# A change to a kernel

A Trainium2 kernel in raw Bass. Each change is traced through the code before it is run; then its result is given, and at the end why.

## The inputs

From the reference program:

~~~python
kernel_name = 'mk_flamingo_gated_d1_seqx_r8_256cd6'
~~~

The reference program's inputs, by name, type and shape:

~~~text
x: float32 [8, 256, 128]
ctx_512: float32 [8, 256, 64]
g_xattn: float32 [1]
g_ffn: float32 [1]
L0_xattn_Wk: float32 [128, 128]
L0_xattn_bk: float32 [128]
L0_xattn_Wq: float32 [128, 128]
L0_xattn_bq: float32 [128]
L0_xattn_Wv: float32 [128, 128]
L0_xattn_bv: float32 [128]
L0_xattn_Wck: float32 [64, 128]
L0_xattn_bck: float32 [128]
L0_xattn_Wcq: float32 [128, 128]
L0_xattn_bcq: float32 [128]
L0_xattn_Wcv: float32 [64, 128]
L0_xattn_bcv: float32 [128]
L0_xattn_Wp: float32 [128, 128]
L0_xattn_bp: float32 [128]
L0_ffn_w1: float32 [8, 512, 128]
L0_ffn_w2: float32 [8, 128, 256]
L0_ffn_router_w: float32 [8, 128]
~~~

## The kernel

This version passes the check below. Parts that the changes do not touch are left out, as marked.

~~~python
from contextlib import ExitStack
import concourse.bass as bass
from concourse import mybir
F32 = mybir.dt.float32
F32R = mybir.dt.float32r
BF16 = mybir.dt.bfloat16
ALU = mybir.AluOpType
ACT = mybir.ActivationFunctionType
AX_X = mybir.AxisListType.X
P = 128
NB, T, C = 8, 256, 128
CC = 64
H, D = 16, 8
QT = T // P
NTILE = NB * QT
STEPS = 8
GH = 4
# ... lines 18 to 27 stand in the diff
CHUNK = 512
# ... lines 29 to 35 stand in the diff
        def sb(name, shape, dt=F32):
            return attention.enter_context(nc.sbuf_tensor(name, shape, dt))
        def sem(name):
            return es.enter_context(nc.semaphore(name))
        x_all = kept("x_all", [P, NTILE, C])
        tgate = kept("tgate", [P, 2])
# ... lines 42 to 53 stand in the diff
        wv_sb = sb("wv_sb", [P, C])
        wcv_sb = sb("wcv_sb", [CC, C])
        wp_sb = sb("wp_sb", [P, C])
        bvp_sb = sb("bvp_sb", [P, 3, C])
        gate_sb = sb("gate_sb", [P, 2])
# ... lines 59 to 65 stand in the diff
        ctxT = sb("ctxT", [CC, T])
        stats = sb("stats", [P, QT, 6])
        meanvar = sb("meanvar", [P, QT, 2])
        vareps = sb("vareps", [P, QT])
        rstd = sb("rstd", [P, QT])
        part = sb("part", [P, 4, 3, T], BF16)
# ... lines 72 to 75 left out
        mparts = sb("mparts", [P, 2, QT, 3, GH], BF16)
        mrows = sb("mrows", [3 * GH, 2, T], BF16)
        probs = sb("probs", [P, 2 * GH, 2 * T])
        o_sb = sb("o_sb", [P, 2, 2 * T])
        rden = sb("rden", [P, 2, QT, GH])
        ynorm = sb("ynorm", [P, 2, QT, GH, D])
# ... lines 82 to 89 stand in the diff
        bank_o = psum[:, 4, :]
# ... lines 91 to 97 stand in the diff
        ln_step = sem("ln_step")
        rooted = sem("rooted")
        front_filled = sem("front_filled")
# ... lines 101 to 106 stand in the diff
        msplit = sem("msplit")
        m_turned = sem("m_turned")
        m_copied = sem("m_copied")
        m_placed = [sem("m_placed0"), sem("m_placed1")]
        shifted = sem("shifted")
        exped = sem("exped")
        weighed = sem("weighed")
        o_copied = sem("o_copied")
        o_turned = sem("o_turned")
# ... lines 116 to 137 stand in the diff
                    nc.tensor.matmul(a[:, 0:P], identb[:, :], mask_qk[:, :], start=False, stop=True)
                    nc.tensor.matmul(a[:, P:P + T], q[:, P:T], k[:, :], start=True, stop=True)
                    mm = nc.tensor.matmul(a[:, T:T + P], identb[:, :], mask_qk[:, :], start=False, stop=True,
                                          skip_group_check=True)
                else:
                    nc.tensor.matmul(a[:, 0:T], q[:, 0:P], k[:, :], start=True, stop=True)
                    mm = nc.tensor.matmul(a[:, T:2 * T], q[:, P:T], k[:, :], start=True, stop=True)
                mm.then_inc(scored, 1)
                yield
        def pe_shifted(pe, b, par, s):
            attn, h0 = group(s)
            for j in range(GH):
                if j == 0:
                    pe.wait_ge(m_placed[s % 2], 16 * (b * 4 + s // 2 + 1))
                u = (b * STEPS + s) * GH + j
# ... lines 153 to 159 stand in the diff
                    nc.tensor.matmul(s_b[:, 0:P], identb[:, :], mask_kq[:, :], start=False, stop=True,
                                     skip_group_check=True)
                    nc.tensor.matmul(s_b[:, T:T + P], k[:, P:T], q[:, P:T], start=True, stop=False)
                    mm = nc.tensor.matmul(s_b[:, T:T + P], identb[:, :], mask_kq[:, :], start=False, stop=True)
                else:
                    nc.tensor.matmul(s_b[:, 0:T], k[:, 0:P], q[:, :], start=True, stop=True)
                    mm = nc.tensor.matmul(s_b[:, T:2 * T], k[:, P:T], q[:, :], start=True, stop=True)
                mm.then_inc(shifted, 1)
                yield
        def pe_weigh(pe, b, par, s):
            attn, h0 = group(s)
            g = b * STEPS + s
            pe.wait_ge(exped, GH * (g + 1))
# ... lines 173 to 176 left out
            for key_tile in range(2):
                for j in range(GH):
                    first = key_tile == 0
                    skip = P if attn == 0 and not first else 0
                    pr = probs[:, GH * (s % 2) + j, T * key_tile:T * (key_tile + 1) - skip]
                    mm = nc.tensor.matmul(bank_o[QUAD * j:QUAD * (j + 1), T * attn + skip:T * (attn + 1)],
                                          vext[:, par, attn, key_tile, h0 + j, :], pr, start=first,
                                          stop=True, skip_group_check=True)
            mm.then_inc(weighed, 1)
        def pe_turn_max(pe, b, s):
# ... lines 187 to 190 left out
            for t in range(QT):
                mm = nc.tensor.transpose(bank_m[0:3 * GH, P * t:P * (t + 1)],
                                         mparts[:, s % 2, t, :, :].rearrange("p c h -> p (c h)"), identb[:, :])
            mm.then_inc(m_turned, 1)
        def pe_turn_out(pe, b, r):
# ... lines 196 to 201 left out
            for n in range(4):
                mm = nc.tensor.transpose(bank_t[:, P * n:P * (n + 1)], o_sb[:, r % 2, P * n:P * (n + 1)],
                                         ident[:, :])
            mm.then_inc(o_turned, 1)
        def pe_turn_y(pe, b):
            pe.wait_ge(normed, 3 * 4 * (b + 1))
            for t in range(QT):
                mm = nc.tensor.transpose(bank_t[:, P * t:P * (t + 1)], y_sb[:, t, :], ident[:, :])
            mm.then_inc(y_turned, 1)
        def pe_project(pe, b):
            pe.wait_ge(y_copied, b + 1)
            for t in range(QT):
                mm = nc.tensor.matmul(bank_t[:, P * t:P * (t + 1)], yT[:, P * t:P * (t + 1)], wp_sb[:, :],
                                      start=True, stop=True)
            mm.then_inc(projected, 1)
        def pe_front(pe, b, par, item):
            if item == 0:
                if not (isinstance(b, int) and b == 0):
                    pe.wait_ge(front_dve, 10 * b)
                pe.wait_ge(ln_step, 7 * (b + 1))
                for t in range(QT):
                    mm = nc.tensor.transpose(bank_f[:, P * t:P * (t + 1)], xn[:, t, :], ident[:, :])
            elif item in (1, 2, 5):
                if item == 1:
                    pe.wait_ge(front_act, 6 * b + 1)
                elif item == 2:
                    pe.wait_ge(front_dve, 10 * b + 1)
                else:
                    pe.wait_ge(front_dve, 10 * b + 5)
                mm = nc.tensor.matmul(bank_f[:, 0:T], wqk_sb[:, {1: 0, 2: 1, 5: 2}[item], :], xnT[:, :],
                                      start=True, stop=True)
            elif item == 3:
                pe.wait_ge(front_dve, 10 * b + 3)
                if isinstance(b, int):
                    pe.wait_ge(ctx_loaded[par], 16 * (b // 2 + 1))
                else:
                    pe.wait_ge(ctx_loaded[par], 8 * (b - par) + 16)
                pe.nop(nofuse=True)
                for t in range(QT):
                    mm = nc.tensor.transpose(bank_f[0:CC, P * t:P * (t + 1)], ctx_sb[:, par, t, :], ident[:, :])
            elif item == 4:
                pe.wait_ge(front_act, 6 * b + 4)
                mm = nc.tensor.matmul(bank_f[:, 0:T], wck_sb[:, :], ctxT[:, :], start=True, stop=True)
            else:
                pe.wait_ge(front_dve, 10 * b + (7 if item == 6 else 9))
                src, w = (xnT, wv_sb) if item == 6 else (ctxT, wcv_sb)
                for t in range(QT):
                    mm = nc.tensor.matmul(bank_f[:, P * t:P * (t + 1)], src[:, P * t:P * (t + 1)], w[:, :],
                                          start=True, stop=True)
            mm.then_inc(front_filled, 1)
        def later(b, par, s, by):
            return (b, par, s + by) if s + by < STEPS else (b + 1, 1 - par, s + by - STEPS)
        def pe_batch(pe, b, par, first=False, last=False):
            for s in range(STEPS):
                ahead = None if last and s + LEAD >= STEPS else pe_scores(pe, *later(b, par, s, LEAD))
                shift = pe_shifted(pe, b, par, s)
                for j in range(GH):
# ... lines 259 to 262 left out
                    if j == 0:
                        if s == 2 and not first:
                            pe_project(pe, b - 1)
                        if s > 0:
# ... lines 267 to 274 stand in the diff
                            pe_turn_max(pe, tb, ts)
                        if s == 1 and not first:
                            pe_turn_y(pe, b - 1)
                        if s % 2 == 0 and s > 0:
# ... lines 279 to 286 stand in the diff
            for t in range(QT):
                nc.vector.bn_stats(stats[:, t, :], x_all[:, QT * b + t, :]).then_inc(ln_step, 1)
            for t in range(QT):
                dve.wait_ge(ln_step, 7 * b + 1 + t)
                dve.nop(nofuse=True)
# ... lines 292 to 295 left out
            for t in range(QT):
                nc.vector.tensor_scalar(xn[:, t, :], x_all[:, QT * b + t, :], meanvar[:, t, 0:1], rstd[:, t:t + 1],
                                        ALU.subtract, ALU.mult).then_inc(ln_step, 1)
        def dve_max(dve, b, s):
            attn, _ = group(s)
            for j in range(GH):
                g = b * STEPS + s
                dve.wait_ge(scored, GH * g + j + 1)
# ... lines 304 to 314 left out
        def dve_front(dve, b, par, item):
            if item in (1, 2, 4, 5):
                n = {1: Q, 2: K, 4: KC, 5: QC}[item]
                dve.wait_ge(front_act, 6 * b + {1: 2, 2: 3, 4: 5, 5: 6}[item])
                step = 10 * b + {1: 0, 2: 2, 4: 4, 5: 6}[item]
                nc.vector.scalar_tensor_tensor(out=resid[:, n, :], in0=bank_f[:, 0:T], scalar=bqk_sb[:, n:n + 1],
                                               in1=part[:, n, 0, :], op0=ALU.add, op1=ALU.subtract)\
                    .then_inc(front_dve, 1)
                dve.wait_ge(front_dve, step + 1)
                nc.vector.tensor_copy(part[:, n, 1, :], resid[:, n, :]).then_inc(front_dve, 1)
            elif item in (6, 7):
                dve.wait_ge(front_filled, 8 * b + item + 1)
                if not (isinstance(b, int) and b < 2):
                    dve.wait_ge(weighed, STEPS * (b - 1))
                attn = item - 6
                nc.vector.tensor_tensor(
                    vext[:, par, attn, :, :, 0:D],
                    bank_f[:, 0:T].rearrange("p (t h d) -> p t h d", t=QT, d=D),
                    bvp_sb[:, attn, :].rearrange("p (h d) -> p h d", d=D).unsqueeze(1).to_broadcast([P, QT, H, D]),
                    ALU.add).then_inc(front_dve, 1)
        def dve_norm_out(dve, b, r):
# ... lines 336 to 338 left out
            nc.vector.reciprocal(rden[:, :, :, :], t[:, :, :, :, D]).then_inc(normed, 1)
# ... lines 340 to 360 left out
        def dve_batch(dve, b, par, first=False, last=False):
            for s in range(STEPS):
# ... lines 363 to 365 left out
                if not (last and s + LEAD >= STEPS):
                    ab, _, a_s = later(b, par, s, LEAD)
                    ahead = dve_max(dve, ab, a_s)
# ... lines 369 to 376 stand in the diff
                        if s % 2 == 0 and s > 0:
# ... lines 378 to 385 stand in the diff
            g = b * STEPS + s
            for j in range(GH):
                act.wait_ge(shifted, GH * g + j + 1)
                if j == 0 and not (isinstance(g, int) and g < 2):
# ... lines 390 to 393 left out
        def act_front(act, b, item):
            if item > 5:
                return
            act.wait_ge(front_filled, 8 * b + item + 1)
            if item == 0:
                nc.scalar.copy(xnT[:, :], bank_f[:, 0:T]).then_inc(front_act, 1)
            elif item == 3:
                nc.scalar.copy(ctxT[:, :], bank_f[0:CC, 0:T]).then_inc(front_act, 1)
# ... lines 402 to 408 stand in the diff
            g = b * STEPS + s
            act.wait_ge(m_turned, g + 1)
            if not (isinstance(g, int) and g < 2):
                act.wait_ge(m_placed[s % 2], 16 * (b * 4 + s // 2))
            nc.scalar.copy(mrows[:, s % 2, :], bank_m[0:3 * GH, 0:T]).then_inc(m_copied, 1)
        def act_copy_out(act, b, r):
            act.wait_ge(weighed, b * STEPS + 2 * r + 2)
# ... lines 416 to 418 left out
        def act_copy_y(act, b):
            act.wait_ge(y_turned, b + 1)
            nc.scalar.copy(yT[:, :], bank_t[:, 0:T]).then_inc(y_copied, 1)
        def act_batch(act, b, par, first=False, last=False):
            for s in range(STEPS):
                e = act_exp(act, b, s)
                for j in range(GH):
                    next(e)
                    if j == 1:
                        if s % 2 == 0 and s > 0:
# ... lines 429 to 444 stand in the diff
            mp = mparts[:, s % 2]
            pool.wait_ge(maxed, GH * (g + 1))
            pool.nop(nofuse=True)
            nc.gpsimd.tensor_scalar(negmax[:, :, :], rowmax[:, s % 4], -1.0, None, ALU.mult).then_inc(msplit, 1)
# ... lines 449 to 462 left out
        def pool_low(pool, b, n):
            pool.wait_ge(front_dve, 10 * b + 2 * n + 2)
            nc.gpsimd.tensor_tensor(part[:, n, 2, :], resid[:, n, :], part[:, n, 1, :], ALU.subtract)\
                .then_inc(low_done, 1)
        def pool_root(pool, b):
# ... lines 468 to 479 stand in the diff
                if s == 0 and not last:
                    pool_root(pool, b + 1)
                if not last and 2 <= s <= 5:
                    pool_low(pool, b + 1, s - 2)
                if not (last and s + LEAD >= STEPS):
# ... lines 485 to 487 left out
                    pool_weights(pool, b)
        def sp_place_max(sp, b, par, s):
            attn, h0 = group(s)
# ... lines 491 to 513 stand in the diff
                    if not first:
# ... lines 515 to 538 stand in the diff
                run(eng, 2 * i + 1, 1)
                run(eng, 2 * i + 2, 0)
            run(eng, NB - 1, 1, last=True)
        with nc.Block() as block:
            @block.sync
            def _(sp):
# ... lines 545 to 563 stand in the diff
                n = 0
                for m, fill in ((ident, 0.0), (identb, 0.0), (mask_qk, 0.0), (mask_kq, 0.0)):
                    nc.gpsimd.memset(m[:, :], fill).then_inc(const_pool, 1)
                nc.gpsimd.memset(minus_half[:, :], -0.5).then_inc(const_pool, 1)
                pool.wait_ge(const_pool, 5)
                for m in (ident, identb):
                    nc.gpsimd.affine_select(out=m[:, :], in_=m[:, :], compare_op=ALU.not_equal, fill=1.0, base=0,
                                            pattern=[[-1, P]], channel_multiplier=1).then_inc(const_pool, 1)
                nc.gpsimd.affine_select(out=mask_qk[:, :], in_=mask_qk[:, :], compare_op=ALU.is_ge, fill=MASKED,
# ... lines 573 to 588 stand in the diff
                for s in range(TURN):
                    act_copy_max(act, 0, s)
                batches(act, act_batch)
                act_copy_out(act, NB - 1, 3)
# ... lines 593 to 607 stand in the diff
                    dve_front(dve, 0, 0, item)
                for s in range(LEAD):
                    for _step in dve_max(dve, 0, s):
                        pass
                batches(dve, dve_batch)
                dve_norm_out(dve, NB - 1, 3)
                dve_residual(dve, NB - 1)
# ... lines 615 to 622 stand in the diff
                    for _step in pe_scores(pe, 0, 0, s):
                        pass
                    if s > 0:
                        pe_turn_max(pe, 0, s - 1)
                batches(pe, pe_batch)
                pe_weigh(pe, NB - 1, 1, STEPS - 1)
                pe_turn_out(pe, NB - 1, 3)
# ... lines 630 to 638 stand in the diff
    def sem(name):
        return es.enter_context(nc.semaphore(name))
    NTOK = NB * T
    xn2 = sb("xn2", [P, CT, C])
# ... lines 643 to 661 left out
    comb_t = sb("comb_t", [3 * NE, NTOK], BF16)
    pick = sb("pick", [3 * NE, NE, P], BF16)
    silu = sb("silu", [P, IT, CHUNK])
    gated = sb("gated", [P, IT, CHUNK])
    y = sb("y", [P, 2, IT, CHUNK])
    y_hi = sb("y_hi", [P, 2, IT, CHUNK], F32R)
    y_lo = sb("y_lo", [P, 2, IT, CHUNK], F32R)
# ... lines 669 to 678 stand in the diff
    routed, shifted_logits, expo_done, route_step = sem("routed"), sem("shifted_logits"), sem("expo_done"), sem("route_step")
    comb_step, comb_turned, comb_copied = sem("comb_step"), sem("comb_turned"), sem("comb_copied")
    comb_spread, comb_read = sem("comb_spread"), sem("comb_read")
    gate_ready, gate_read = sem("gate_ready"), sem("gate_read")
    up_ready, up_read = sem("up_ready"), sem("up_read")
    y_ready, y_rounded, y_split = sem("y_ready"), sem("y_rounded"), sem("y_split")
    gated_done = sem("gated_done")
    down_done = sem("down_done")
    out_ready, out_copied, out_turned, out_added, stored = (
        sem("out_ready"), sem("out_copied"), sem("out_turned"), sem("out_added"), sem("stored"))
    ROUTE = 12
    NORM = 2 * CT + 1 + CT
    with nc.Block() as block:
        @block.gpsimd
        def _(pool):
            nc.gpsimd.memset(pick[:, :, :], 0.0).then_inc(consts, 1)
# ... lines 695 to 704 left out
            with pool.Fori(0, NCHUNK) as c:
                pool.wait_ge(norm_step, NORM * c + 2 * CT + 1)
                nc.gpsimd.tensor_tensor(rstd2[:, :], vareps2[:, :], minus_half[:, :], ALU.pow).then_inc(rooted2, 1)
# ... lines 708 to 712 left out
            pool.nop().then_inc(y_split, 4)
            with pool.Fori(0, NCHUNK) as c:
                for e in range(NE):
                    for k in range(IT):
# ... lines 717 to 719 left out
                        nc.gpsimd.tensor_tensor(y_lo[:, e % 2, k, :], y[:, e % 2, k, :],
                                                y_hi[:, e % 2, k, :].bitcast(F32), ALU.subtract).then_inc(y_split, 1)
        @block.scalar
        def _(act):
            with act.Fori(0, NCHUNK) as c:
                act.wait_ge(x_turned, c + 1)
                nc.scalar.copy(x_hi[:, bass.ds(c * CHUNK, CHUNK)], bank_turn).then_inc(x_rounded, 1)
                act.wait_ge(shifted_logits, c + 1)
                nc.scalar.activation(expo[:, :, :], logit[:, :, :], ACT.Exp).then_inc(expo_done, 1)
            act.nop().then_inc(gate_read, 2)
            act.nop().then_inc(out_copied, 1)
# ... lines 731 to 751 left out
        def _(dve):
            dve.wait_ge(consts, 6)
            with dve.Fori(0, NCHUNK) as c:
# ... lines 755 to 763 left out
                for t in range(CT):
                    nc.vector.tensor_scalar(xn2[:, t, :], x_all[:, CT * c + t, :], meanvar2[:, t, 0:1],
                                            rstd2[:, t:t + 1], ALU.subtract, ALU.mult).then_inc(norm_step, 1)
# ... lines 767 to 773 left out
                nc.vector.tensor_tensor(logit[:, :, :], r, top[:, :].unsqueeze(2).to_broadcast([P, CT, NE]),
                                        ALU.subtract).then_inc(shifted_logits, 1)
# ... lines 776 to 807 left out
                nc.vector.tensor_copy(combparts[:, :, 1, :], combres[:, :, :]).then_inc(comb_step, 1)
                dve.wait_ge(comb_step, 2 * c + 1)
                nc.vector.tensor_tensor(combparts[:, :, 2, :], combres[:, :, :], combparts[:, :, 1, :],
# ... lines 811 to 819 stand in the diff
                    for k in range(IT):
                        n = (c * NE + e) * IT + k
                        dve.wait_ge(up_ready, n + 1)
                        dve.wait_ge(gate_read, n + 3)
                        nc.vector.tensor_tensor(gated[:, k, :], silu[:, k, :], bank_up[k], ALU.mult)\
                            .then_inc(up_read, 1)
# ... lines 826 to 832 stand in the diff
                dve.wait_ge(out_turned, c + 2)
                for t in range(CT):
                    op = nc.vector.scalar_tensor_tensor(out=x_all[:, CT * c + t, :], in0=bank_turn[:, P * t:P * (t + 1)],
                                                        scalar=tgate[:, 1:2], in1=x_all[:, CT * c + t, :],
                                                        op0=ALU.mult, op1=ALU.add)
                op.then_inc(out_added, 1)
        @block.tensor
        def _(pe):
            with pe.Fori(0, NCHUNK) as c:
                pe.wait_ge(norm_step, NORM * (c + 1))
                for t in range(CT):
                    mm = nc.tensor.transpose(bank_turn[:, P * t:P * (t + 1)], xn2[:, t, :], ident[:, :])
                mm.then_inc(x_turned, 1)
                pe.wait_ge(x_copied, c + 1)
                for t in range(CT):
                    mm = nc.tensor.matmul(bank_route[:, NE * t:NE * (t + 1)], x_t[:, P * t:P * (t + 1)], rw_sb[:, :],
                                          start=True, stop=True)
                mm.then_inc(routed, 1)
# ... lines 851 to 857 stand in the diff
            pe.wait_ge(x_split, NCHUNK)
            pe.nop().then_inc(down_done, 4)
            pe.nop().then_inc(out_turned, 1)
            with pe.Fori(0, NCHUNK) as c:
                tok = bass.ds(c * CHUNK, CHUNK)
                def up(e, k):
                    n = (c * NE + e) * IT + k
                    for bank, col, read, ready in ((bank_gate[k], P * k, gate_read, gate_ready),
                                                   (bank_up[k], INTER + P * k, up_read, up_ready)):
                        pe.wait_ge(read, n + 1)
                        for i, (w, xx) in enumerate(((w_hi, x_hi), (w_hi, x_lo), (w_lo, x_hi))):
                            mm = nc.tensor.matmul(bank, w[:, e, col:col + P], xx[:, tok], start=i == 0, stop=i == 2)
                        mm.then_inc(ready, 1)
                def down(e, k):
                    n = (c * NE + e) * IT + k
# ... lines 873 to 886 stand in the diff
                        if e > 0:
                            down(e - 1, k)
                for k in range(IT):
                    down(NE - 1, k)
                pe.wait_ge(down_done, (c + 1) * NE * IT + 4)
# ... lines 892 to 894 left out
                for t in range(CT):
                    mm = nc.tensor.transpose(bank_turn[:, P * t:P * (t + 1)], out_t[:, P * t:P * (t + 1)], ident[:, :])
                mm.then_inc(out_turned, 1)
        @block.sync
        def _(sp):
            with sp.Fori(0, NCHUNK) as c:
                sp.wait_ge(out_added, c + 2)
                sp.nop(nofuse=True)
                sp.dma_start(out[:, bass.ds(c * CT, CT), :], x_all[:, bass.ds(c * CT, CT), :]).then_inc(stored, 16)
            sp.wait_ge(stored, 16 * NCHUNK)
def kernel(**inputs):
    import numpy as np
    from concourse import bacc
    from concourse.bass_utils import run_bass_kernel_spmd
# ... lines 909 to 915 stand in the diff
        "x": np.ascontiguousarray(a("x").reshape(NTILE, P, C).transpose(1, 0, 2)),
        "ctx_in": np.ascontiguousarray(tiles(a("ctx_512")).transpose(0, 2, 1, 3)),
        "gates": np.concatenate([a("g_xattn"), a("g_ffn")]),
        "wqk": np.ascontiguousarray(np.stack([turned(a(x + n)) for n in ("Wq", "Wk", "Wcq")], 1)),
        "wck": turned(a(x + "Wck")),
# ... lines 921 to 933 stand in the diff
    return r.results[0]["out"].transpose(1, 0, 2).reshape(NB, T, C)
~~~

## The check

Each version is built for the chip and then run in the instruction-level simulator with its race detector on. The run must end, and the outputs must be finite and agree with the reference within bounds. A version can fail by a data race, a semaphore race, a deadlock, NaN or inf, wrong values, a read of memory that it has not written, or a refusal by the build. The simulator fills memory that was never written with NaN and refuses most reads of bytes that still belong to an earlier tile.

## Change 1, to the kernel above

~~~diff
--- before.py
+++ after.py
@@ -18,10 +18,11 @@
 QUAD = P // GH
 SCALE = float(D) ** -0.5
 MASKED = -1e30
+BF16_ONES = 0x3F803F80
 EPS = 1e-5
-PRODUCTS = [(0, 0), (0, 1), (0, 2), (1, 0), (1, 1), (2, 0)]
-HEAD_ROWS = len(PRODUCTS) * D
-ROWS = 2 * HEAD_ROWS
+NP = 3
+PART_ROWS = NP * D
+ROWS = 96
 MROWS = ROWS + 3
 Q, K, KC, QC = range(4)
 NE, INTER, TOPK = 8, 256, 2
@@ -29,7 +30,8 @@
 NCHUNK = NB * T // CHUNK
 CT = CHUNK // P
 IT = INTER // P
-def gated_attention_experts(nc, x, ctx_in, gates, wqk, wck, bqk, wv, wcv, wp, bvp, w1t, w2t, rwt, out):
+WCOLS = 2 * INTER + IT * C
+def gated_attention_experts(nc, x, ctx_in, gates, wqk, wck, bqk, wv, wcv, wp, bvp, w12t, rwt, scratch, out):
     with ExitStack() as es, ExitStack() as attention:
         def kept(name, shape, dt=F32):
             return es.enter_context(nc.sbuf_tensor(name, shape, dt))
@@ -42,12 +44,11 @@
         ident = kept("ident", [P, P])
         identb = kept("identb", [P, P], BF16)
         minus_half = kept("minus_half", [P, CT])
-        w1_hi = kept("w1_hi", [P, NE, 2 * INTER], F32R)
-        w1_lo = kept("w1_lo", [P, NE, 2 * INTER], F32R)
-        w2_hi = kept("w2_hi", [P, NE, IT, C], F32R)
-        w2_lo = kept("w2_lo", [P, NE, IT, C], F32R)
+        w_hi = kept("w_hi", [P, NE, WCOLS], F32R)
+        w_lo = kept("w_lo", [P, NE, WCOLS], F32R)
         rw_sb = kept("rw_sb", [P, NE])
         ctx_sb = sb("ctx_sb", [P, 2, QT, CC])
+        w_stage = sb("w_stage", [P, WCOLS])
         wqk_sb = sb("wqk_sb", [P, 3, C])
         wck_sb = sb("wck_sb", [CC, C])
         bqk_sb = sb("bqk_sb", [P, 4])
@@ -59,7 +60,7 @@
         mask_qk = sb("mask_qk", [P, P], BF16)
         mask_kq = sb("mask_kq", [P, P], BF16)
         qstack = sb("qstack", [MROWS, 2, 2, H, T], BF16)
-        kstack = sb("kstack", [MROWS, 2, 2, H // 2, T], BF16)
+        kstack = sb("kstack", [MROWS, 2, 2, H, T], BF16)
         vext = sb("vext", [P, 2, 2, QT, H, QUAD])
         xn = sb("xn", [P, QT, C])
         xnT = sb("xnT", [P, T])
@@ -82,8 +83,6 @@
         y_sb = sb("y_sb", [P, QT, C])
         yT = sb("yT", [P, T])
         proj_b = sb("proj_b", [P, QT, C])
-        w1_sb = sb("w1_sb", [P, NE, 2 * INTER])
-        w2_sb = sb("w2_sb", [P, NE, IT, C])
         psum = es.enter_context(nc.psum_tensor("psum", [P, 8, 512], F32))
         bank_a = [psum[:, 0, :], psum[:, 1, :]]
         bank_b = [psum[:, 2, :], psum[:, 3, :]]
@@ -91,7 +90,7 @@
         bank_t = psum[:, 5, :]
         bank_f = psum[:, 6, :]
         bank_m = psum[:, 7, :].bitcast(BF16)
-        w_in, x_in, moe_in = sem("w_in"), sem("x_in"), sem("moe_in")
+        w_in, x_in = sem("w_in"), sem("x_in")
         ctx_loaded = [sem("ctx_loaded0"), sem("ctx_loaded1")]
         const_pool, const_dve = sem("const_pool"), sem("const_dve")
         gate_done = sem("gate_done")
@@ -101,6 +100,7 @@
         front_act = sem("front_act")
         front_dve = sem("front_dve")
         low_done = sem("low_done")
+        parts_out = [sem(f"parts_out{n}") for n in range(4)]
         stacked = [sem(f"stacked{n}") for n in range(4)]
         scored = sem("scored")
         maxed = sem("maxed")
@@ -116,22 +116,24 @@
         normed = sem("normed")
         y_turned, y_copied, projected = sem("y_turned"), sem("y_copied"), sem("projected")
         x1_step = sem("x1_step")
+        w_staged = sem("w_staged")
         w_hi_done, w_lo_done = sem("w_hi_done"), sem("w_lo_done")
         def group(s):
             return s % 2, GH * (s // 2)
         LEAD, TURN = 3, 2
+        FRONT_SLOTS = [(0, 3), (1, 1), (1, 3), (2, 1), (2, 3), (3, 1), (3, 3), (4, 1)]
         def pe_scores(pe, b, par, s):
             attn, h0 = group(s)
             for j in range(GH):
                 if s == attn and j == 0:
-                    pe.wait_ge(stacked[QC if attn else Q], 16 * 2 * len(PRODUCTS) * (b + 1))
-                    pe.wait_ge(stacked[KC if attn else K], 16 * 2 * len(PRODUCTS) * (b + 1))
+                    pe.wait_ge(stacked[QC if attn else Q], 16 * NP * (b + 1))
+                    pe.wait_ge(stacked[KC if attn else K], 16 * (b + 1))
                 yield
                 u = (b * STEPS + s) * GH + j
                 if not (isinstance(u, int) and u < 2):
                     pe.wait_ge(maxed, u - 1)
                 q = qstack[0:ROWS, par, attn, h0 + j, :]
-                k = kstack[0:ROWS, par, attn, (h0 + j) % (H // 2), :]
+                k = kstack[0:ROWS, par, attn, h0 + j, :]
                 a = bank_a[j % 2]
                 if attn == 0:
                     nc.tensor.matmul(a[:, 0:P], q[:, 0:P], k[:, 0:P], start=True, stop=False)
@@ -153,7 +155,7 @@
                 if not (isinstance(u, int) and u < 2):
                     pe.wait_ge(exped, u - 1)
                 q = qstack[0:MROWS, par, attn, h0 + j, :]
-                k = kstack[0:MROWS, par, attn, (h0 + j) % (H // 2), :]
+                k = kstack[0:MROWS, par, attn, h0 + j, :]
                 s_b = bank_b[j % 2]
                 if attn == 0:
                     nc.tensor.matmul(s_b[:, 0:T], k[:, 0:P], q[:, :], start=True, stop=True)
@@ -267,8 +269,8 @@
                             pe_weigh(pe, b, par, s - 1)
                         elif not first:
                             pe_weigh(pe, b - 1, 1 - par, STEPS - 1)
-                    if j == 1 and not last and 1 <= s <= 4:
-                        pe_front(pe, b + 1, 1 - par, 2 * s - 2)
+                    if not last and (s, j) in FRONT_SLOTS:
+                        pe_front(pe, b + 1, 1 - par, FRONT_SLOTS.index((s, j)))
                     if j == 2:
                         if not (last and s + TURN >= STEPS):
                             tb, _, ts = later(b, par, s, TURN)
@@ -279,8 +281,6 @@
                             pe_turn_out(pe, b, s // 2 - 1)
                         elif s == 0 and not first:
                             pe_turn_out(pe, b - 1, 3)
-                    if j == 3 and not last and 1 <= s <= 4:
-                        pe_front(pe, b + 1, 1 - par, 2 * s - 1)
         def dve_norm_x(dve, b):
             if not (isinstance(b, int) and b == 0):
                 dve.wait_ge(front_filled, 8 * (b - 1) + 1)
@@ -369,8 +369,8 @@
                 for j in range(GH):
                     if ahead:
                         next(ahead)
-                    if j == 1 and not last and 1 <= s <= 4:
-                        dve_front(dve, b + 1, 1 - par, 2 * s - 2)
+                    if not last and (s, j) in FRONT_SLOTS:
+                        dve_front(dve, b + 1, 1 - par, FRONT_SLOTS.index((s, j)))
                     if j == 0 and s == 2 and not first:
                         dve_residual(dve, b - 1)
                     if j == 2:
@@ -378,8 +378,6 @@
                             dve_norm_out(dve, b, s // 2 - 1)
                         elif s == 0 and not first:
                             dve_norm_out(dve, b - 1, 3)
-                    if j == 3 and not last and 1 <= s <= 4:
-                        dve_front(dve, b + 1, 1 - par, 2 * s - 1)
         def act_exp(act, b, s):
             attn, _ = group(s)
             width = P + T if attn == 0 else 2 * T
@@ -402,7 +400,7 @@
             else:
                 n = {1: Q, 2: K, 4: KC, 5: QC}[item]
                 if not (isinstance(b, int) and b == 0):
-                    act.wait_ge(stacked[n], 16 * 2 * len(PRODUCTS) * b)
+                    act.wait_ge(parts_out[n], 16 * b)
                 nc.scalar.activation(part[:, n, 0, :], bank_f[:, 0:T], ACT.Identity, bias=bqk_sb[:, n:n + 1])\
                     .then_inc(front_act, 1)
         def act_copy_max(act, b, s):
@@ -429,16 +427,14 @@
                             act_copy_out(act, b, s // 2 - 1)
                         elif s == 0 and not first:
                             act_copy_out(act, b - 1, 3)
-                        if not last and 1 <= s <= 4:
-                            act_front(act, b + 1, 2 * s - 2)
                     if j == 2:
                         if not (last and s + TURN >= STEPS):
                             tb, _, ts = later(b, par, s, TURN)
                             act_copy_max(act, tb, ts)
                         if s == 1 and not first:
                             act_copy_y(act, b - 1)
-                    if j == 3 and not last and 1 <= s <= 4:
-                        act_front(act, b + 1, 2 * s - 1)
+                    if not last and (s, j) in FRONT_SLOTS:
+                        act_front(act, b + 1, FRONT_SLOTS.index((s, j)))
         def pool_split_max(pool, b, s):
             g = b * STEPS + s
             n = 5 * g
@@ -468,12 +464,11 @@
             pool.wait_ge(ln_step, 7 * b + 5)
             nc.gpsimd.tensor_tensor(rstd[:, :], vareps[:, :], minus_half[:, 0:QT], ALU.pow).then_inc(rooted, 1)
         def pool_weights(pool, e):
-            nc.gpsimd.tensor_copy(w1_hi[:, e, :], w1_sb[:, e, :]).then_inc(w_hi_done, 1)
-            nc.gpsimd.tensor_copy(w2_hi[:, e], w2_sb[:, e]).then_inc(w_hi_done, 1)
-            pool.wait_ge(w_hi_done, 2 * e + 2)
-            nc.gpsimd.tensor_tensor(w1_lo[:, e, :], w1_sb[:, e, :], w1_hi[:, e, :].bitcast(F32), ALU.subtract)\
-                .then_inc(w_lo_done, 1)
-            nc.gpsimd.tensor_tensor(w2_lo[:, e], w2_sb[:, e], w2_hi[:, e].bitcast(F32), ALU.subtract)\
+            pool.wait_ge(w_staged, 16 * (e + 1))
+            pool.nop(nofuse=True)
+            nc.gpsimd.tensor_copy(w_hi[:, e, :], w_stage[:, :]).then_inc(w_hi_done, 1)
+            pool.wait_ge(w_hi_done, e + 1)
+            nc.gpsimd.tensor_tensor(w_lo[:, e, :], w_stage[:, :], w_hi[:, e, :].bitcast(F32), ALU.subtract)\
                 .then_inc(w_lo_done, 1)
         def pool_batch(pool, b, par, first=False, last=False):
             for s in range(STEPS):
@@ -491,23 +486,24 @@
             sp.wait_ge(m_copied, b * STEPS + s + 1)
             sp.dma_start(qstack[ROWS:MROWS, par, attn, h0:h0 + GH, :], mrows[:, s % 2, :])\
                 .then_inc(m_placed[s % 2], 16)
-        def sp_stack(sp, b, par, n, which):
+        def sp_parts_out(sp, b, n):
+            sp.wait_ge(low_done, 4 * b + n + 1)
+            if not (isinstance(b, int) and b == 0):
+                sp.nop(nofuse=True)
+                sp.wait_ge(stacked[n], 16 * (NP if n in (Q, QC) else 1) * b)
+            sp.dma_start(scratch[n].rearrange("a p t -> p a t"), part[:, n, :, :]).then_inc(parts_out[n], 16)
+        def sp_stack(sp, b, par, n):
             attn = n // 2
-            stack = qstack if n in (Q, QC) else kstack
-            side = 0 if n in (Q, QC) else 1
-            sp.wait_ge(front_act, 6 * b + {Q: 2, K: 3, KC: 5, QC: 6}[n])
-            if which:
-                sp.nop(nofuse=True)
-                sp.wait_ge(low_done, 4 * b + n + 1)
-            for c, parts in enumerate(PRODUCTS):
-                p = parts[side]
-                if (p > 0) != which:
-                    continue
-                for e in range(2):
-                    rows = slice(HEAD_ROWS * e + D * c, HEAD_ROWS * e + D * (c + 1))
-                    cols = slice(H // 2 * e, H // 2 * (e + 1)) if side == 0 else slice(0, H // 2)
-                    sp.dma_start(stack[rows, par, attn, cols, :], part[64 * e:64 * (e + 1), n, p, :])\
-                        .then_inc(stacked[n], 16)
+            sp.wait_ge(parts_out[n], 16 * (b + 1))
+            parts = scratch[n].rearrange("a (d h) t -> a d (h t)", d=D)
+            if n in (K, KC):
+                sp.dma_start(kstack[0:NP * PART_ROWS, par, attn, :, :].rearrange("p h t -> p (h t)"),
+                             parts.unsqueeze(0).to_broadcast([NP, NP, D, H * T])).then_inc(stacked[n], 16)
+            else:
+                for a in range(NP):
+                    rows = slice(PART_ROWS * a, PART_ROWS * (a + 1))
+                    sp.dma_start(qstack[rows, par, attn, :, :].rearrange("p h t -> p (h t)"),
+                                 parts[a].unsqueeze(0).to_broadcast([NP, D, H * T])).then_inc(stacked[n], 16)
         def sp_batch(sp, b, par, first=False, last=False):
             for s in range(STEPS):
                 if s == 0 and not last:
@@ -515,24 +511,36 @@
                         sp.wait_ge(front_filled, 8 * (b - 1) + 4)
                     sp.nop(nofuse=True)
                     sp.dma_start(ctx_sb[:, 1 - par, :, :], ctx_in[b + 1]).then_inc(ctx_loaded[1 - par], 16)
+                if s == 1 and not last:
+                    sp.wait_ge(shifted, b * STEPS * GH + 1)
+                    sp.nop(nofuse=True)
+                if s == 2 and not last:
+                    sp_parts_out(sp, b + 1, Q)
+                if s == 3 and not last:
+                    sp_stack(sp, b + 1, 1 - par, Q)
+                if s == 5 and not last:
+                    sp_stack(sp, b + 1, 1 - par, QC)
+                if s == 5:
+                    if not first:
+                        sp.wait_ge(w_lo_done, b)
+                        sp.nop(nofuse=True)
+                    sp.dma_start(w_stage[:, :], w12t[:, b, :]).then_inc(w_staged, 16)
                 if not (last and s + TURN >= STEPS):
                     sp_place_max(sp, *later(b, par, s, TURN))
-                if last:
-                    continue
-                if s == 1:
-                    sp.wait_ge(shifted, b * STEPS * GH + 1)
-                    sp.nop(nofuse=True)
-                    sp_stack(sp, b + 1, 1 - par, Q, False)
-                elif s == 2:
-                    sp_stack(sp, b + 1, 1 - par, K, False)
-                    sp_stack(sp, b + 1, 1 - par, Q, True)
-                elif s == 3:
-                    sp_stack(sp, b + 1, 1 - par, K, True)
-                    sp_stack(sp, b + 1, 1 - par, KC, False)
-                    sp_stack(sp, b + 1, 1 - par, QC, False)
-                elif s == 4:
-                    sp_stack(sp, b + 1, 1 - par, KC, True)
-                    sp_stack(sp, b + 1, 1 - par, QC, True)
+                if s == 2 and not last:
+                    sp_parts_out(sp, b + 1, K)
+                if s == 3 and not last:
+                    sp_stack(sp, b + 1, 1 - par, K)
+                    sp_parts_out(sp, b + 1, KC)
+                if s == 4 and not last:
+                    sp_stack(sp, b + 1, 1 - par, KC)
+                    sp_parts_out(sp, b + 1, QC)
+        def stack_constants(eng, par, done):
+            def words(rows, stack):
+                return stack[rows, par].rearrange("p a h t -> p (a h t)").bitcast(mybir.dt.uint32)
+            eng.memset(words(slice(64, ROWS), qstack), 0).then_inc(done, 1)
+            eng.memset(words(slice(64, ROWS), kstack), 0).then_inc(done, 1)
+            eng.memset(words(slice(ROWS, MROWS), kstack), BF16_ONES).then_inc(done, 1)
         def batches(eng, run):
             run(eng, 0, 0, first=True)
             with eng.Fori(0, NB // 2 - 1) as i:
@@ -545,19 +553,19 @@
                 for dst, src in ((x_all[:, 0:QT, :], x[:, 0:QT, :]), (x_all[:, QT:, :], x[:, QT:, :])):
                     sp.dma_start(dst, src).then_inc(x_in, 16)
                 for dst, src in ((wqk_sb[:, :, :], wqk), (bqk_sb[:, :], bqk), (wck_sb[:, :], wck),
-                                 (wv_sb[:, :], wv), (wcv_sb[:, :], wcv), (wp_sb[:, :], wp),
+                                 (wv_sb[:, :], wv), (wcv_sb[:, :], wcv), (wp_sb[:, :], wp), (rw_sb[:, :], rwt),
                                  (bvp_sb[:, :, :], bvp.unsqueeze(0).to_broadcast([P, 3, C])),
                                  (gate_sb[:, :], gates.unsqueeze(0).to_broadcast([P, 2]))):
                     sp.dma_start(dst, src).then_inc(w_in, 16)
                 sp.dma_start(ctx_sb[:, 0, :, :], ctx_in[0]).then_inc(ctx_loaded[0], 16)
-                for dst, src in ((w1_sb[:, :, :], w1t), (w2_sb[:, :, :, :], w2t), (rw_sb[:, :], rwt)):
-                    sp.dma_start(dst, src).then_inc(moe_in, 16)
-                sp.wait_ge(const_dve, 1)
-                for which in (False, True):
-                    for n in range(4):
-                        sp_stack(sp, 0, 0, n, which)
+                sp.wait_ge(const_dve, 3)
+                for n in range(4):
+                    sp_parts_out(sp, 0, n)
+                for n in range(4):
+                    sp_stack(sp, 0, 0, n)
                 for s in range(TURN):
                     sp_place_max(sp, 0, 0, s)
+                sp.wait_ge(const_pool, 12)
                 batches(sp, sp_batch)
             @block.gpsimd
             def _(pool):
@@ -573,16 +581,18 @@
                                         base=0, pattern=[[-1, P]], channel_multiplier=1).then_inc(const_pool, 1)
                 nc.gpsimd.affine_select(out=mask_kq[:, :], in_=mask_kq[:, :], compare_op=ALU.is_ge, fill=MASKED,
                                         base=0, pattern=[[1, P]], channel_multiplier=-1).then_inc(const_pool, 1)
+                pool.wait_ge(const_pool, 9)
+                stack_constants(nc.gpsimd, 1, const_pool)
+                pool.wait_ge(const_pool, 12)
                 pool_root(pool, 0)
                 for i in range(4):
                     pool_low(pool, 0, i)
                 for s in range(LEAD):
                     pool_split_max(pool, 0, s)
-                pool.wait_ge(moe_in, 48)
                 batches(pool, pool_batch)
             @block.scalar
             def _(act):
-                act.wait_ge(w_in, 16 * 8)
+                act.wait_ge(w_in, 16 * 9)
                 nc.scalar.activation(tgate[:, :], gate_sb[:, :], ACT.Tanh).then_inc(gate_done, 1)
                 for item in range(8):
                     act_front(act, 0, item)
@@ -593,15 +603,13 @@
                 act_copy_y(act, NB - 1)
             @block.vector
             def _(dve):
-                nc.vector.memset(qstack[:, :, :, :, :].rearrange("p a b h t -> p (a b h t)").bitcast(mybir.dt.uint32),
-                                 0).then_inc(const_dve, 1)
-                nc.vector.memset(kstack[ROWS:MROWS, :, :, :, :], 1.0).then_inc(const_dve, 1)
+                stack_constants(nc.vector, 0, const_dve)
                 nc.vector.memset(vext[:, :, :, :, :, D:D + 1], 1.0).then_inc(const_dve, 1)
                 nc.vector.memset(vext[:, :, :, :, :, 0:D], 0.0).then_inc(const_dve, 1)
                 nc.vector.memset(vext[:, :, :, :, :, D + 1:], 0.0).then_inc(const_dve, 1)
-                dve.wait_ge(const_dve, 5)
+                dve.wait_ge(const_dve, 6)
                 dve.wait_ge(x_in, 32)
-                dve.wait_ge(w_in, 16 * 8)
+                dve.wait_ge(w_in, 16 * 9)
                 dve.wait_ge(gate_done, 1)
                 dve_norm_x(dve, 0)
                 for item in range(8):
@@ -615,8 +623,8 @@
             @block.tensor
             def _(pe):
                 pe.wait_ge(const_pool, 9)
-                pe.wait_ge(const_dve, 5)
-                pe.wait_ge(w_in, 16 * 8)
+                pe.wait_ge(const_dve, 6)
+                pe.wait_ge(w_in, 16 * 9)
                 for item in range(8):
                     pe_front(pe, 0, 0, item)
                 for s in range(LEAD):
@@ -630,9 +638,9 @@
                 pe_turn_y(pe, NB - 1)
                 pe_project(pe, NB - 1)
         attention.close()
-        experts(nc, es, x_all, tgate, ident, identb, w1_hi, w1_lo, w2_hi, w2_lo, rw_sb,
+        experts(nc, es, x_all, tgate, ident, identb, w_hi, w_lo, rw_sb,
                 minus_half, psum, out)
-def experts(nc, es, x_all, tgate, ident, identb, w_hi, w_lo, w2_hi, w2_lo, rw_sb, minus_half,
+def experts(nc, es, x_all, tgate, ident, identb, w_hi, w_lo, rw_sb, minus_half,
             psum, out):
     def sb(name, shape, dt=F32):
         return es.enter_context(nc.sbuf_tensor(name, shape, dt))
@@ -669,10 +677,10 @@
     out_t = sb("out_t", [P, CHUNK])
     bank_gate = [psum[:, k, :] for k in range(IT)]
     bank_up = [psum[:, IT + k, :] for k in range(IT)]
-    bank_comb = psum[:, 4, :]
+    bank_comb = [psum[:, 4, :], psum[:, 7, :]]
     bank_out = psum[:, 5, :]
     bank_turn = psum[:, 6, :]
-    bank_route = psum[:, 7, :]
+    bank_route = psum[:, 5, :]
     consts = sem("consts")
     norm_step, rooted2 = sem("norm_step"), sem("rooted2")
     x_turned, x_rounded, x_copied, x_split = sem("x_turned"), sem("x_rounded"), sem("x_copied"), sem("x_split")
@@ -811,9 +819,9 @@
                                         ALU.subtract).then_inc(comb_step, 1)
                 dve.wait_ge(comb_turned, c + 1)
                 nc.vector.tensor_copy(comb_t[:, bass.ds(c * CHUNK, CHUNK)],
-                                      bank_comb.bitcast(BF16)[0:3 * NE, 0:CHUNK]).then_inc(comb_copied, 1)
+                                      bank_comb[0].bitcast(BF16)[0:3 * NE, 0:CHUNK]).then_inc(comb_copied, 1)
             dve.nop().then_inc(up_read, 2)
-            dve.nop().then_inc(comb_read, 1)
+            dve.nop().then_inc(comb_read, 2)
             dve.nop().then_inc(out_added, 1)
             with dve.Fori(0, NCHUNK) as c:
                 for e in range(NE):
@@ -826,7 +834,7 @@
                         dve.wait_ge(up_read, n + 3)
                         dve.wait_ge(comb_spread, c * NE + e + 1)
                         dve.wait_ge(y_split, n + 1)
-                        op = nc.vector.tensor_tensor(y[:, e % 2, k, :], gated[:, k, :], bank_comb, ALU.mult)
+                        op = nc.vector.tensor_tensor(y[:, e % 2, k, :], gated[:, k, :], bank_comb[e % 2], ALU.mult)
                         op.then_inc(y_ready, 1)
                     dve.wait_ge(y_ready, (c * NE + e + 1) * IT)
                     dve.sem_inc(comb_read, 1)
@@ -851,7 +859,7 @@
                 pe.wait_ge(comb_step, 2 * c + 2)
                 pe.nop(nofuse=True)
                 for t in range(CT):
-                    mm = nc.tensor.transpose(bank_comb.bitcast(BF16)[0:3 * NE, P * t:P * (t + 1)],
+                    mm = nc.tensor.transpose(bank_comb[0].bitcast(BF16)[0:3 * NE, P * t:P * (t + 1)],
                                              combparts[:, t, :, :].rearrange("p c e -> p (c e)"), identb[:, :])
                 mm.then_inc(comb_turned, 1)
             pe.wait_ge(comb_copied, NCHUNK)
@@ -873,14 +881,15 @@
                     pe.wait_ge(y_split, n + 5)
                     if e == 0 and k == 0:
                         pe.wait_ge(out_copied, c + 1)
-                    for i, (w, yy) in enumerate(((w2_hi, y_hi), (w2_hi, y_lo), (w2_lo, y_hi))):
-                        mm = nc.tensor.matmul(bank_out, w[:, e, k, :], yy[:, e % 2, k, :],
+                    col = 2 * INTER + C * k
+                    for i, (w, yy) in enumerate(((w_hi, y_hi), (w_hi, y_lo), (w_lo, y_hi))):
+                        mm = nc.tensor.matmul(bank_out, w[:, e, col:col + C], yy[:, e % 2, k, :],
                                               start=e + k + i == 0, stop=e == NE - 1 and k == IT - 1 and i == 2)
                     mm.then_inc(down_done, 1)
                 for e in range(NE):
                     pe.wait_ge(comb_read, c * NE + e + 1)
                     pe.nop(nofuse=True)
-                    nc.tensor.matmul(bank_comb, pick[:, e, :], comb_t[:, tok], start=True, stop=True)\
+                    nc.tensor.matmul(bank_comb[e % 2], pick[:, e, :], comb_t[:, tok], start=True, stop=True)\
                         .then_inc(comb_spread, 1)
                     for k in range(IT):
                         up(e, k)
@@ -909,7 +918,7 @@
     def a(name):
         return np.asarray(inputs[name])
     def turned(w):
-        return np.ascontiguousarray(w.reshape(*w.shape[:-1], 2, H // 2, D).swapaxes(-1, -2).reshape(w.shape))
+        return np.ascontiguousarray(w.reshape(*w.shape[:-1], H, D).swapaxes(-1, -2).reshape(w.shape))
     x = "L0_xattn_"
     tiles = lambda t: t.reshape(NB, QT, P, t.shape[-1])
     arrays = {
@@ -921,13 +930,15 @@
         "bqk": np.ascontiguousarray(np.stack([turned(a(x + n)) for n in ("bq", "bk", "bck", "bcq")], 1)),
         "wv": a(x + "Wv"), "wcv": a(x + "Wcv"), "wp": a(x + "Wp"),
         "bvp": np.stack([a(x + n) for n in ("bv", "bcv", "bp")]),
-        "w1t": np.ascontiguousarray(a("L0_ffn_w1").transpose(2, 0, 1)),
-        "w2t": np.ascontiguousarray(a("L0_ffn_w2").reshape(NE, C, IT, P).transpose(3, 0, 2, 1)),
+        "w12t": np.concatenate([
+            a("L0_ffn_w1").transpose(2, 0, 1),
+            a("L0_ffn_w2").reshape(NE, C, IT, P).transpose(3, 0, 2, 1).reshape(P, NE, IT * C)], 2),
         "rwt": np.ascontiguousarray(a("L0_ffn_router_w").T),
     }
     nc = bacc.Bacc("TRN2", target_bir_lowering=False, num_devices=1)
     args = {n: nc.dram_tensor(n, v.shape, mybir.dt.from_np(v.dtype), kind="ExternalInput").ap()
             for n, v in arrays.items()}
+    args["scratch"] = [nc.dram_tensor(f"parts{n}", (NP, P, T), BF16, kind="Internal").ap() for n in range(4)]
     args["out"] = nc.dram_tensor("out", (P, NTILE, C), F32, kind="ExternalOutput").ap()
     gated_attention_experts(nc, **args)
     r = run_bass_kernel_spmd(nc, [arrays], core_ids=[0])
~~~

### Trace

1. Hunks in order.
 - Constants: NP=3, PART_ROWS=24, ROWS=96, MROWS=99, WCOLS=768.
 - Signature: w12t and scratch replace w1t and w2t.
 - SBUF: w_hi/w_lo [P,8,768], new w_stage, kstack doubled to 16 heads, w1_sb/w2_sb gone.
 - Semaphores: moe_in gone; parts_out[4] and w_staged new.
 - PE/DVE/ACT: FRONT_SLOTS moves the front items one slot earlier; kstack is indexed by h0+j.
 - ACT front waits on parts_out; pool_weights waits on w_staged.
 - SP: sp_parts_out, a new sp_stack and a new order; stack_constants.
 - Prologue counts: w_in 9, const_dve 6, const_pool 12.
 - Experts: two bank_comb banks (4, 7), bank_route on bank 5, down weights taken from w_hi/w_lo.
 - Host: turned, w12t, scratch.

2. Space. kstack grows by 2·2·8·256·2 = 16 KiB and w_stage adds 3 KiB. w1_sb (16 KiB) and w2_sb (8 KiB) leave. Net -5 KiB; w_hi+w_lo are the same size as the four old tensors.

3. Are the row products paired properly? `turned` now orders columns as d·16+h, so `"a (d h) t -> a d (h t)"` gives row d, heads×T contiguous. The K source is broadcast over a leading 3, so kstack row 24r+8a+d holds part a. A Q DMA fills rows 24a..24a+23 with three copies of part a. The contraction therefore covers all nine (q part, k part) pairs, a superset of the former six. Head h0+j is the natural head for q, k and vext. Destination [72,4096] and source [3,3,8,4096] have equal element counts; the removed DMA likewise paired an [8,8,256] destination with a [64,256] source. Each destination element is named once, and only the source repeats.

4. Are rows 72–95 and 96–98 initialised? stack_constants zeroes 64–95 of both stacks and writes ones into kstack 96–98. The value 0x3F803F80 spans bits 29 to 7, 23 bits, so it is exact even through an fp32 immediate. Start partitions are 64 and 96. qstack rows 96–98 get no memset; pe_scores reads `0:ROWS`, and pe_shifted waits m_placed before `0:MROWS`.
 Rows 64–71 are hit by both memset and DMA. For par 0, `sp.wait_ge(const_dve, 3)` precedes the stacks, and the first three DVE increments are these memsets. For par 1, `sp.wait_ge(const_pool, 12)` precedes batches. PE waits only const_pool 9, but its par 1 reads follow a stacked wait on a DMA issued after SP saw 12. That chain is ordered.

5. Counts. Pool: 4+1+2+2=9, then `wait_ge(const_pool, 9)`, then 3 more gives 12. PE's wait at 9 cannot be met by the later three. DVE: 3+3=6. w_in: wqk, bqk, wck, wv, wcv, wp, rw, bvp, gate = 9 DMAs. Q and QC: 3·16 per batch against `16 * NP * (b + 1)`. K and KC: 16 per batch.

6. Is part overwritten too early? sp_parts_out(b,n) reads all three parts after low_done 4b+n+1; Pool reached it through front_dve, and DVE through front_act, so parts 0, 1 and 2 are written. ACT of the next batch waits `parts_out[n], 16 * b` before part 0. DVE's resid and part 1 writes follow ACT's front_act, and Pool's part 2 follows DVE. Scratch reuse: `stacked[n]` at 16·NP·b or 16·b holds back the next store, and the stack load waits parts_out 16(b+1), so the DRAM dependency has a completion semaphore, which the Trainium skill's DMA page requires of a DMA reading an earlier DMA's bytes. Stack reuse: `shifted` at 32b+1 at s=1 shows batch b-1's matmuls on 1-par finished.

7. Can the earlier front slots deadlock? In batch b, PE at (0,3) waits ln_step 7(b+2), needing DVE's norm of b+1 and Pool's pool_root(b+1), which is at Pool s=0. The dve_norm_x call is in left-out lines at the head of the DVE loop; its exact s is not shown. Were it s=0, it would depend only on past front_filled and pool_root. Item 1 at (1,1) uses ACT's item 0 copy from (0,3); the three engines issue items at identical slots. Item 3 at (2,1) needs the ctx load from SP s=0. Items 6 and 7 at (3,3),(4,1) wait weighed 8b, met by the weigh at s=0.

8. SP order. At s=2 it waits for low Q (Pool s=2, after the split of group 4), places group 4, then waits for low K (Pool s=3, after the split of group 5). Group 5's scores come at PE s=2, which needs only group 2 placed. At s=3, low KC needs Pool s=4, hence group 6 scores at PE s=3, needing group 3 placed at SP s=1. At s=4, group 6 is placed and then low QC waits on Pool s=5, hence PE s=4, needing group 4 placed at SP s=2. At s=5 the QC stack is issued; PE first wants it in s=6. PE s=5 wants Q and K, issued at SP s=3. No cycle. The moved `shifted` wait at s=1 needs batch b's first group, placed a batch earlier.

9. w_stage. SP at s=5 waits w_lo_done b, so both reads for e=b-1 are complete; Pool waits w_staged 16(b+1) and then w_hi_done e+1. The condition guarding `pool_weights(pool, b)` is left out. At Pool s=5 or later it is safe, since SP s=5 needs nothing later from Pool. At Pool s=4 or earlier it would cut off low QC, and SP would never reach s=5. That is a residual doubt; the printed lines do not settle it.

10. Experts. comb_read starts at 2. Spread n waits n+1, so n-1 reads have finished, which includes n-2, the previous user of its bank; NE=8 keeps the parity across chunks. DVE reads `bank_comb[e % 2]` after comb_spread. bank_route shares bank 5 with bank_out, but bank_out's first matmul follows `comb_copied, NCHUNK`, after DVE's routing reads. Bank 7 is otherwise unused here. Other run-ahead is held by gate_read, up_read and y_split, which are separate.

11. Host. w1 transposed is [128,8,512]; w2 transposed is [128,8,2·128], with k-major columns. `col = 2 * INTER + C * k` gives 512 and 640. Names in args match the signature. scratch is Internal and fully stored before each load.

12. Weighing. Every changed count and buffer reuse that can be seen closes. The riskiest new access is the stack DMA's read of scratch, closed by `sp.wait_ge(parts_out[n], 16 * (b + 1))` and the stacked wait before the next store. The remaining risk is a deadlock through the unseen slot of pool_weights or dve_norm_x. The forecast is that the version passes.

Verdict before the run: it passes the check (chance of passing: 78 in 100).

### Result

The version passed the check.

## Why change 1 passed

A near version read memory that it had not written, or went out of bounds:

~~~text
RuntimeError: Attempt to read data for sbuf tensor kstack (id: 27) accessed memory that's partially uninitialized
~~~

From that version to this one (the hunks that bear on the fault; 2 others are left out):

~~~diff
--- before.py
+++ after.py
@@ -535,4 +536,10 @@
                     sp_stack(sp, b + 1, 1 - par, KC)
                     sp_parts_out(sp, b + 1, QC)
+        def stack_constants(eng, par, done):
+            def words(rows, stack):
+                return stack[rows, par].rearrange("p a h t -> p (a h t)").bitcast(mybir.dt.uint32)
+            eng.memset(words(slice(64, ROWS), qstack), 0).then_inc(done, 1)
+            eng.memset(words(slice(64, ROWS), kstack), 0).then_inc(done, 1)
+            eng.memset(words(slice(ROWS, MROWS), kstack), BF16_ONES).then_inc(done, 1)
         def batches(eng, run):
             run(eng, 0, 0, first=True)
@@ -552,5 +559,5 @@
                     sp.dma_start(dst, src).then_inc(w_in, 16)
                 sp.dma_start(ctx_sb[:, 0, :, :], ctx_in[0]).then_inc(ctx_loaded[0], 16)
-                sp.wait_ge(const_dve, 1)
+                sp.wait_ge(const_dve, 3)
                 for n in range(4):
                     sp_parts_out(sp, 0, n)
@@ -559,4 +566,5 @@
                 for s in range(TURN):
                     sp_place_max(sp, 0, 0, s)
+                sp.wait_ge(const_pool, 12)
                 batches(sp, sp_batch)
             @block.gpsimd
@@ -574,4 +582,7 @@
                 nc.gpsimd.affine_select(out=mask_kq[:, :], in_=mask_kq[:, :], compare_op=ALU.is_ge, fill=MASKED,
                                         base=0, pattern=[[1, P]], channel_multiplier=-1).then_inc(const_pool, 1)
+                pool.wait_ge(const_pool, 9)
+                stack_constants(nc.gpsimd, 1, const_pool)
+                pool.wait_ge(const_pool, 12)
                 pool_root(pool, 0)
                 for i in range(4):
@@ -593,11 +604,9 @@
             @block.vector
             def _(dve):
-                nc.vector.memset(qstack[:, :, :, :, :].rearrange("p a b h t -> p (a b h t)").bitcast(mybir.dt.uint32),
-                                 0).then_inc(const_dve, 1)
-                nc.vector.memset(kstack[ROWS:MROWS, :, :, :, :], 1.0).then_inc(const_dve, 1)
+                stack_constants(nc.vector, 0, const_dve)
                 nc.vector.memset(vext[:, :, :, :, :, D:D + 1], 1.0).then_inc(const_dve, 1)
                 nc.vector.memset(vext[:, :, :, :, :, 0:D], 0.0).then_inc(const_dve, 1)
                 nc.vector.memset(vext[:, :, :, :, :, D + 1:], 0.0).then_inc(const_dve, 1)
-                dve.wait_ge(const_dve, 5)
+                dve.wait_ge(const_dve, 6)
                 dve.wait_ge(x_in, 32)
                 dve.wait_ge(w_in, 16 * 9)
~~~

The easiest place to break is the padding. The DMAs fill rows 0 to 71 (`kstack[0:NP * PART_ROWS, ...]`, 3·24 = 72), while `k = kstack[0:ROWS, par, attn, h0 + j, :]` reads rows 0 to 95. Rows 72 to 95 have no DMA writer. The line that keeps this right is `eng.memset(words(slice(64, ROWS), kstack), 0)`, run on DVE for par 0 and on Pool for par 1.

The near version zeroed all of `qstack`, but in `kstack` it set only `kstack[ROWS:MROWS, :, :, :, :]`, rows 96 to 98. Its message, a read of `kstack` that is "partially uninitialized", fits rows 72 to 95; the message prints no rows, yet the printed lines leave no other `kstack` rows unwritten. Zeros in `qstack` do not help, since the read itself is refused. That rule comes from the check and the message.

The memset starts at row 64, so it also covers rows 64 to 71, which the DMAs write later. `sp.wait_ge(const_dve, 3)` orders that for par 0, and `sp.wait_ge(const_pool, 12)` before `batches` for par 1. PE's par 1 reads then follow through `stacked`. Dropping either wait is not run.

On a chip. No chip run of this version is shown, and a pass in the simulator leaves that open.

The trace in hindsight. Step 4 decided it: it names rows 72–95, their zeroing in both stacks, and the two waits that order the overlap on rows 64–71. Step 12 ranked the `scratch` read as riskiest, whereas the near version broke on the padding that step 4 had closed. Recounted: 72 DMA rows, 9 on `const_pool` and then 12, 6 on `const_dve`, 9 DMAs on `w_in`, net -5 KiB.

Step 7 left open where `dve_norm_x` is called, and step 9 the condition guarding `pool_weights`; both stand in left-out lines. The pass settles that neither place deadlocks in the simulator.

To carry over. When a matmul operand is padded to more rows than its DMAs fill, check that both operands' padding rows are written, in every buffer half, and that a memset overlapping the DMA rows is waited for before those DMAs.
